# A change to a kernel

A Trainium2 kernel in Tile for eight cores. Each change is traced through the code before it is run; then its result is given, and at the end why.

## The inputs

From the reference program:

~~~python
kernel_name = 'mk_perceiver_d1_seqx_r4_82156e'
~~~

The reference program's inputs, by name, type and shape, before any split over the cores:

~~~text
x: bfloat16 [64, 32, 256]
ctx_1024: bfloat16 [64, 257, 256]
L0_xattn_Wk: bfloat16 [256, 256]
L0_xattn_Wv: bfloat16 [256, 256]
L0_xattn_bv: bfloat16 [256]
L0_xattn_Wq: bfloat16 [256, 256]
L0_xattn_bq: bfloat16 [256]
L0_xattn_Wo: bfloat16 [256, 256]
L0_xattn_bo: bfloat16 [256]
L0_attn_w_qkv: bfloat16 [256, 3072]
L0_attn_w_gate: bfloat16 [256, 1024]
L0_attn_w_out: bfloat16 [1024, 256]
L0_ffn_gate_w: bfloat16 [8, 256]
L0_ffn_w1: bfloat16 [8, 1024, 256]
L0_ffn_w2: bfloat16 [8, 256, 1024]
L0_ffn_w3: bfloat16 [8, 1024, 256]
~~~

## The kernel

This version passes the check below.

~~~python
import numpy as np
import ml_dtypes
from concourse import mybir
from concourse.libnrt import PhysicalAddress
from concourse.replica_groups import get_dma_mask_from_physical, logical_to_physical_core_id
BF = mybir.dt.bfloat16
F32 = mybir.dt.float32
U32 = mybir.dt.uint32
ACT = mybir.ActivationFunctionType
OP = mybir.AluOpType
AX = mybir.AxisListType
GROUPS = [list(range(8))]
ALL = ("core_a", "core_b", "hbm")
EPS = 1e-5
CAP = 128
def input_shard_spec():
    return {
        "x": (ALL, None, None),
        "ctx_1024": (ALL, None, None),
        "L0_ffn_w1": (ALL, None, None),
        "L0_ffn_w2": (ALL, None, None),
        "L0_ffn_w3": (ALL, None, None),
    }
def _constants():
    p = np.arange(128)
    eye = (p[:, None] == p[None, :])
    batch_of = (p[:, None] // 32 == np.arange(4)[None, :])
    causal = (p[:, None] // 32 == p[None, :] // 32) & (p[:, None] <= p[None, :])
    before = p[:, None] < p[None, :]
    slots = np.broadcast_to(np.arange(1, 2 * CAP + 1)[None, :], (128, 2 * CAP))
    experts = np.broadcast_to(np.arange(8)[None, :], (128, 8))
    early = np.concatenate([eye, batch_of], axis=1)
    late = np.concatenate([causal, before, np.ones((128, 128)), slots, experts], axis=1)
    return early.astype(ml_dtypes.bfloat16), late.astype(ml_dtypes.bfloat16)
def kernel(tc, ins, outs):
    nc = tc.nc
    pe, dve, act, pool = nc.tensor, nc.vector, nc.scalar, nc.gpsimd
    out = outs[0]
    early_np, late_np = _constants()
    early_d = nc.inline_tensor(early_np, name="early_consts")
    late_d = nc.inline_tensor(late_np, name="late_consts")
    with tc.sbuf_pool(name="sb", bufs=1) as sb, \
            tc.sbuf_pool(name="wk", bufs=2) as wk, \
            tc.psum_pool(name="ps", bufs=6) as ps, \
            tc.psum_pool(name="pt", bufs=2) as pt, \
            tc.manual_schedule(engines={mybir.EngineType.PE, mybir.EngineType.Activation, mybir.EngineType.DVE}):
        def bank(name):
            return ps.tile([128, 512], F32, name=name, tag="mm")
        def tbank(name):
            return pt.tile([128, 1024], BF, name=name, tag="tp")
        early = sb.tile([128, 132], BF, name="early")
        late = sb.tile([128, 3 * 128 + 2 * CAP + 8], BF, name="late")
        xin = sb.tile([128, 2, 256], BF, name="xin")
        wq = sb.tile([128, 2, 256], BF, name="wq")
        wk_ = sb.tile([128, 2, 256], BF, name="wkx")
        wv = sb.tile([128, 2, 256], BF, name="wv")
        wo = sb.tile([128, 2, 256], BF, name="wo")
        rows = sb.tile([1, 3, 256], BF, name="rows")
        ctx = [sb.tile([128, 4, 2, 256], BF, name=f"ctx{t}") for t in range(2)]
        cl = [sb.tile([4, 256], BF, name=f"cl{t}") for t in range(2)]
        gw = sb.tile([8, 256], BF, name="gw")
        wqkv = [sb.tile([128, 2, 1024], BF, name=f"wqkv{c}") for c in range(3)]
        wgate = sb.tile([128, 2, 1024], BF, name="wgate")
        wout = sb.tile([128, 8, 256], BF, name="wout")
        w1 = sb.tile([128, 8, 256], BF, name="w1")
        w3 = sb.tile([128, 8, 256], BF, name="w3")
        w2 = sb.tile([128, 2, 1024], BF, name="w2")
        def two(ap):
            return ap.rearrange("(a p) d -> p a d", p=128)
        ld = nc.sync.dma_start
        def load_ctx(b, q):
            q(out=ctx[b // 4][:, b % 4], in_=ins["ctx_1024"][b, 0:256, :].rearrange("(k p) d -> p k d", p=128))
        sc = act.dma_start
        ld(out=xin[:], in_=two(ins["x"][:].rearrange("b t d -> (b t) d")))
        sc(out=early[:], in_=early_d[:])
        ld(out=wq[:], in_=two(ins["L0_xattn_Wq"][:]))
        sc(out=wk_[:], in_=two(ins["L0_xattn_Wk"][:]))
        load_ctx(0, ld)
        sc(out=rows[:, 0, :], in_=ins["L0_xattn_bq"][:].unsqueeze(0))
        load_ctx(1, ld)
        for t in range(2):
            sc(out=cl[t][:], in_=ins["ctx_1024"][4 * t:4 * t + 4, 256, :])
        load_ctx(2, ld)
        load_ctx(3, sc)
        ld(out=wo[:], in_=two(ins["L0_xattn_Wo"][:]))
        ld(out=wv[:], in_=two(ins["L0_xattn_Wv"][:]))
        ld(out=rows[:, 1, :], in_=ins["L0_xattn_bv"][:].unsqueeze(0))
        ld(out=rows[:, 2, :], in_=ins["L0_xattn_bo"][:].unsqueeze(0))
        for b in range(4, 8):
            load_ctx(b, ld)
        for c in range(2):
            ld(out=wqkv[c][:], in_=two(ins["L0_attn_w_qkv"][:, 1024 * c:1024 * c + 1024]))
        ld(out=late[:], in_=late_d[:])
        ld(out=wqkv[2][:], in_=two(ins["L0_attn_w_qkv"][:, 2048:3072]))
        ld(out=wgate[:], in_=two(ins["L0_attn_w_gate"][:]))
        ld(out=gw[:], in_=ins["L0_ffn_gate_w"][:])
        ld(out=wout[:], in_=two(ins["L0_attn_w_out"][:]))
        ld(out=w1[:], in_=two(ins["L0_ffn_w1"][0]))
        ld(out=w3[:], in_=two(ins["L0_ffn_w3"][0]))
        ld(out=w2[:], in_=two(ins["L0_ffn_w2"][0]))
        ident = early[:, 0:128]
        batch_of = early[:, 128:132]
        causal = late[:, 0:128]
        before = late[:, 128:256]
        ones = late[:, 256:384]
        slots = late[:, 384:384 + 2 * CAP]
        experts = late[:, 384 + 2 * CAP:]
        causal4 = causal.unsqueeze(1).to_broadcast([128, 4, 128])
        warm = sb.tile([128, 512], BF, name="warm")
        dve.memset(warm[:], 0.0)
        one_row = sb.tile([1, 128], BF, name="one_row")
        dve.memset(one_row[:], 1.0)
        neg_half = sb.tile([128, 1], F32, name="neg_half")
        dve.memset(neg_half[:], -0.5)
        vv = sb.tile([128, 2, 16, 65], BF, name="vv")
        dve.memset(vv[:, :, :, 64:65], 1.0)
        everys = [sb.tile([128, 8, 2, 128], BF, name=f"every{dh}") for dh in range(2)]
        identf = sb.tile([128, 128], F32, name="identf")
        def keep_warm(n, rhs):
            wp = bank("warm_ps")
            for i in range(n):
                pe.matmul(wp[:], warm[:, 0:128], rhs, start=True, stop=True)
        def stats(src, tag):
            mv = sb.tile([128, 2], F32, name=f"mv_{tag}")
            rs = sb.tile([128, 1], F32, name=f"rs_{tag}")
            st = sb.tile([128, 6], F32, name=f"st_{tag}")
            dve.bn_stats(st[:], src)
            dve.bn_aggr(mv[:], st[:])
            dve.tensor_scalar(rs[:], mv[:, 1:2], EPS, None, op0=OP.add)
            pool.tensor_tensor(rs[:], rs[:], neg_half[:], op=OP.pow)
            return mv, rs
        def normalize(dst, src, mv, rs):
            dve.tensor_scalar(dst, src, mv[:, 0:1], rs[:], op0=OP.subtract, op1=OP.mult)
        def transpose_tok(src, dst, tag, copy):
            tb = tbank(f"tb_{tag}")
            for h in range(2):
                pe.transpose(tb[:, h * 128:h * 128 + 128], src[:, h * 128:h * 128 + 128], ident)
            copy(dst, tb[:, 0:256].rearrange("p (h t) -> p h t", h=2))
        amat = sb.tile([128, 2, 256], BF, name="amat")
        mmat = sb.tile([128, 2, 256], BF, name="mmat")
        woT = sb.tile([128, 2, 256], BF, name="woT")
        qb = sb.tile([128, 2], F32, name="qb")
        crow = sb.tile([1, 256], BF, name="crow")
        cb = sb.tile([128, 256], BF, name="cb")
        cols = sb.tile([128, 4], BF, name="cols")
        xc = sb.tile([128, 2, 256], F32, name="xc")
        x1 = sb.tile([128, 2, 256], F32, name="x1")
        x2 = sb.tile([128, 2, 256], F32, name="x2")
        ctxT = [sb.tile([128, 2, 4, 257], BF, name=f"ctxT{t}") for t in range(2)]
        xnT = [sb.tile([128, 2, 128], BF, name=f"xnT{t}") for t in range(2)]
        qT = [sb.tile([128, 2, 128], BF, name=f"qT{t}") for t in range(2)]
        pr = [sb.tile([128, 257], BF, name=f"pr{t}") for t in range(2)]
        pl = [sb.tile([128, 4], BF, name=f"pl{t}") for t in range(2)]
        sm = [sb.tile([128, 1], F32, name=f"sm{t}") for t in range(2)]
        rc = [sb.tile([128, 1], F32, name=f"rc{t}") for t in range(2)]
        pT = [sb.tile([128, 2, 128], BF, name=f"pT{t}") for t in range(2)]
        plT = [sb.tile([4, 128], BF, name=f"plT{t}") for t in range(2)]
        oT = [sb.tile([128, 2, 128], BF, name=f"oT{t}") for t in range(2)]
        def fold_qk():
            amat_ps = bank("amat_ps")
            for dh in range(2):
                for eh in range(2):
                    pe.matmul(amat_ps[:, dh * 256:dh * 256 + 256], wq[:, eh, dh * 128:dh * 128 + 128], wk_[:, eh, :], start=(eh == 0), stop=(eh == 1))
            act.copy(amat[:], amat_ps[:].rearrange("p (a d) -> p a d", a=2))
        def bias_cols(j):
            col_ps = bank(f"col_ps{j}")
            for eh in range(2):
                pe.matmul(col_ps[:, eh:eh + 1], rows[0:1, j, eh * 128:eh * 128 + 128], one_row[0:1, 0:1], start=True, stop=True)
            act.copy(cols[:, 2 * j:2 * j + 2], col_ps[:, 0:2])
        def fold_bq():
            qb_ps = bank("qb_ps")
            for dh in range(2):
                for eh in range(2):
                    pe.matmul(qb_ps[:, dh:dh + 1], wk_[:, eh, dh * 128:dh * 128 + 128], cols[:, eh:eh + 1], start=(eh == 0), stop=(eh == 1))
            act.copy(qb[:], qb_ps[:, 0:2])
        def transpose_wo():
            tb = tbank("woT")
            for eh in range(2):
                for fh in range(2):
                    pe.transpose(tb[:, eh * 256 + fh * 128:eh * 256 + fh * 128 + 128], wo[:, fh, eh * 128:eh * 128 + 128], ident)
            act.copy(woT[:], tb[:, 0:512].rearrange("p (a d) -> p a d", a=2))
        def fold_vo():
            mmat_ps = bank("mmat_ps")
            for dh in range(2):
                for eh in range(2):
                    pe.matmul(mmat_ps[:, dh * 256:dh * 256 + 256], wv[:, eh, dh * 128:dh * 128 + 128], woT[:, eh, :], start=(eh == 0), stop=(eh == 1))
            act.copy(mmat[:], mmat_ps[:].rearrange("p (a d) -> p a d", a=2))
            crow_ps = bank("crow_ps")
            for eh in range(2):
                pe.matmul(crow_ps[0:1, 0:256], cols[:, 2 + eh:3 + eh], woT[:, eh, :], start=(eh == 0), stop=False)
            pe.matmul(crow_ps[0:1, 0:256], one_row[0:1, 0:1], rows[0:1, 2, :], start=False, stop=True)
            act.copy(crow[:], crow_ps[0:1, 0:256])
        def bias_rows():
            cb_ps = bank("cb_ps")
            pe.matmul(cb_ps[:, 0:256], one_row[0:1, :], crow[:], start=True, stop=True)
            act.copy(cb[:], cb_ps[:, 0:256])
            for t in range(2):
                pool.tensor_tensor(xc[:, t], xin[:, t], cb[:], op=OP.add)
        def queries(t):
            q_ps = bank(f"q_ps{t}")
            for oh in range(2):
                for dh in range(2):
                    pe.matmul(q_ps[:, oh * 128:oh * 128 + 128], amat[:, dh, oh * 128:oh * 128 + 128], xnT[t][:, dh, :], start=(dh == 0), stop=(dh == 1))
            for oh in range(2):
                dve.tensor_scalar(qT[t][:, oh, :], q_ps[:, oh * 128:oh * 128 + 128], qb[:, oh:oh + 1], 1.0 / 16.0, op0=OP.add, op1=OP.mult)
        def last_keys():
            tb = tbank("clT")
            for t in range(2):
                for dh in range(2):
                    pe.transpose(tb[:, (t * 2 + dh) * 4:(t * 2 + dh) * 4 + 4], cl[t][:, dh * 128:dh * 128 + 128], ident[0:4, 0:4])
            for t in range(2):
                act.copy(ctxT[t][:, :, :, 256], tb[:, t * 8:t * 8 + 8].rearrange("p (h b) -> p h b", h=2))
        def context(t, b2):
            tb = tbank(f"ctxT{t}{b2}")
            tv = tb[:].rearrange("p (h b k) -> p h b k", h=2, b=2)
            for bi in range(2):
                for kt in range(2):
                    for dh in range(2):
                        pe.transpose(tv[:, dh, bi, kt * 128:kt * 128 + 128], ctx[t][:, 2 * b2 + bi, kt, dh * 128:dh * 128 + 128], ident)
            for dh in range(2):
                eng = dve.tensor_copy if dh == 0 else act.copy
                eng(ctxT[t][:, dh, 2 * b2:2 * b2 + 2, 0:256], tv[:, dh])
        def softmax(t):
            sp = bank(f"s_ps{t}")
            for b in range(4):
                for dh in range(2):
                    pe.matmul(sp[32 * b:32 * b + 32, 0:257], qT[t][:, dh, 32 * b:32 * b + 32], ctxT[t][:, dh, b, :], start=(dh == 0), stop=(dh == 1), tile_position=(0, 32 * b))
            nm = wk.tile([128, 1], F32, name=f"nm{t}", tag=f"nm{t}")
            dve.tensor_reduce(nm[:], sp[:, 0:257], axis=AX.X, op=OP.max, negate=True)
            act.activation(pr[t][:], sp[:, 0:257], ACT.Exp, bias=nm[:], scale=1.0, accum_out=sm[t][:])
            dve.tensor_tensor(pl[t][:], batch_of, pr[t][:, 256:257].to_broadcast([128, 4]), op=OP.mult)
            dve.reciprocal(rc[t][:], sm[t][:])
        def probs(t):
            tb = tbank(f"pT{t}")
            for kt in range(2):
                pe.transpose(tb[:, kt * 128:kt * 128 + 128], pr[t][:, kt * 128:kt * 128 + 128], ident)
            pe.transpose(tb[0:4, 256:384], pl[t][:], ident)
            dve.tensor_copy(pT[t][:], tb[:, 0:256].rearrange("p (k t) -> p k t", k=2))
            act.copy(plT[t][:], tb[0:4, 256:384])
        def gather(t):
            o_ps = bank(f"o_ps{t}")
            for dh in range(2):
                pe.matmul(o_ps[:, dh * 128:dh * 128 + 128], cl[t][:, dh * 128:dh * 128 + 128], plT[t][:], start=True, stop=False, skip_group_check=True)
                for b in range(4):
                    for kt in range(2):
                        pe.matmul(o_ps[:, dh * 128 + 32 * b:dh * 128 + 32 * b + 32], ctx[t][:, b, kt, dh * 128:dh * 128 + 128], pT[t][:, kt, 32 * b:32 * b + 32], start=False, stop=(kt == 1), skip_group_check=True)
            act.copy(oT[t][:], o_ps[:, 0:256].rearrange("p (h t) -> p h t", h=2))
        def project(t):
            a_ps = bank(f"a_ps{t}")
            for dh in range(2):
                pe.matmul(a_ps[:, 0:256], oT[t][:, dh, :], mmat[:, dh, :], start=(dh == 0), stop=(dh == 1))
            dve.scalar_tensor_tensor(x1[:, t], a_ps[:, 0:256], rc[t][:], xc[:, t], op0=OP.mult, op1=OP.add)
        gg = sb.tile([128, 2, 16, 64], BF, name="gg")
        xbT = [sb.tile([128, 2, 128], BF, name=f"xbT{t}") for t in range(2)]
        qk = [sb.tile([128, 8, 2, 128], BF, name=f"qk{t}") for t in range(2)]
        og = [sb.tile([128, 16, 64], BF, name=f"og{t}") for t in range(2)]
        ogT = [sb.tile([128, 8, 128], BF, name=f"ogT{t}") for t in range(2)]
        ams = {}
        def features(t, j2):
            f_ps = bank(f"f_ps{t}{j2}")
            for ji in range(2):
                j = 2 * j2 + ji
                for s in range(2):
                    for dh in range(2):
                        pe.matmul(f_ps[:, (2 * ji + s) * 128:(2 * ji + s) * 128 + 128], wqkv[s][:, dh, j * 128:j * 128 + 128], xbT[t][:, dh, :], start=(dh == 0), stop=(dh == 1))
            ex = wk.tile([128, 512], BF, name=f"ex{t}{j2}", tag="ex", bufs=4)
            act.activation(ex[:], f_ps[:], ACT.Exp)
            dve.tensor_scalar(ex[:], ex[:], 1.0, None, op0=OP.min)
            dve.scalar_tensor_tensor(qk[t][:, 2 * j2:2 * j2 + 2].rearrange("p j s t -> p (j s t)"), f_ps[:], 1.0, ex[:], op0=OP.add, op1=OP.max)
        def values(t, c):
            v_ps = bank(f"v_ps{t}{c}")
            for dh in range(2):
                pe.matmul(v_ps[:], xbT[t][:, dh, :], wqkv[2][:, dh, 512 * c:512 * c + 512], start=(dh == 0), stop=(dh == 1))
            act.copy(vv[:, t, 8 * c:8 * c + 8, 0:64], v_ps[:].rearrange("p (h d) -> p h d", h=8))
        def gates(t, c):
            g_ps = bank(f"g_ps{t}{c}")
            for dh in range(2):
                pe.matmul(g_ps[:], xbT[t][:, dh, :], wgate[:, dh, 512 * c:512 * c + 512], start=(dh == 0), stop=(dh == 1))
            act.activation(gg[:, t, 8 * c:8 * c + 8, :], g_ps[:].rearrange("p (h d) -> p h d", h=8), ACT.Tanh, scale=0.5)
        def scores(t, g):
            ats = [bank(f"at_ps{t}{g}{q}") for q in range(2)]
            for q in range(2):
                for i in range(4):
                    j = 4 * g + i
                    pe.matmul(ats[q][:, i * 128:i * 128 + 128], qk[t][64 * q:64 * q + 64, j, 1, :], qk[t][64 * q:64 * q + 64, j, 0, :], start=True, stop=True)
                am = wk.tile([128, 4, 128], BF, name=f"am{t}{g}{q}", tag=f"am{q}", bufs=2)
                dve.tensor_tensor(am[:], ats[q][:].rearrange("p (h t) -> p h t", h=4), causal4, op=OP.mult)
                ams[t, g, q] = am
        def mix(t, g):
            ogv = og[t][:].rearrange("p (g i q) d -> p g q i d", g=2, q=2)
            ggv = gg[:, t].rearrange("p (g i q) d -> p g q i d", g=2, q=2)
            nvs = []
            for q in range(2):
                n_ps = bank(f"n_ps{t}{g}{q}")
                nv = n_ps[:, 0:260].rearrange("p (h d) -> p h d", h=4)
                for i in range(4):
                    pe.matmul(nv[:, i, :], ams[t, g, q][:, i, :], vv[:, t, 8 * g + 2 * i + q, :], start=True, stop=True)
                nvs.append(nv)
            for q in range(2):
                nv = nvs[q]
                dn = wk.tile([128, 4], F32, name=f"dn{t}{g}{q}", tag="dn")
                dve.tensor_scalar(dn[:], nv[:, :, 64], 2.0, 2e-6, op0=OP.mult, op1=OP.add)
                og1 = wk.tile([128, 4, 64], BF, name=f"og1{t}{g}{q}", tag="og1")
                dve.scalar_tensor_tensor(og1[:], ggv[:, g, q], 1.0, nv[:, :, 0:64], op0=OP.add, op1=OP.mult)
                rd = wk.tile([128, 4], F32, name=f"rd{t}{g}{q}", tag="rd")
                dve.reciprocal(rd[:], dn[:])
                pool.tensor_tensor(ogv[:, g, q], og1[:], rd[:].unsqueeze(2).to_broadcast([128, 4, 64]), op=OP.mult)
        def flip(t, half):
            ogf = og[t][:].rearrange("p h d -> p (h d)")
            tb = tbank(f"ogT{t}{half}")
            for kt in range(4):
                pe.transpose(tb[:, kt * 128:kt * 128 + 128], ogf[:, (4 * half + kt) * 128:(4 * half + kt) * 128 + 128], ident)
            act.copy(ogT[t][:, 4 * half:4 * half + 4], tb[:, 0:512].rearrange("p (k t) -> p k t", k=4))
        def output(t):
            y_ps = bank(f"y_ps{t}")
            for kt in range(8):
                pe.matmul(y_ps[:, 0:256], ogT[t][:, kt, :], wout[:, kt, :], start=(kt == 0), stop=(kt == 7))
            dve.tensor_tensor(x2[:, t], x1[:, t], y_ps[:, 0:256], op=OP.add)
        gcT = sb.tile([128, 2, 8], F32, name="gcT")
        def router_weights():
            gsum = sb.tile([8, 1], F32, name="gsum")
            dve.tensor_reduce(gsum[:], gw[:], axis=AX.X, op=OP.add)
            dve.tensor_scalar(gsum[:], gsum[:], 1.0 / 256.0, None, op0=OP.mult)
            gcen = sb.tile([8, 256], F32, name="gcen")
            dve.tensor_scalar(gcen[:], gw[:], gsum[:], None, op0=OP.subtract)
            g_ps = bank("gcT_ps")
            for dh in range(2):
                pe.transpose(g_ps[:, dh * 8:dh * 8 + 8], gcen[:, dh * 128:dh * 128 + 128], identf[0:8, 0:8])
            act.copy(gcT[:], g_ps[:, 0:16].rearrange("p (h e) -> p h e", h=2))
        m8 = sb.tile([128, 2, 8], F32, name="m8")
        i8 = sb.tile([128, 2, 8], U32, name="i8")
        oh = sb.tile([128, 2, 2, 8], F32, name="oh")
        mask = sb.tile([128, 2, 8], BF, name="mask")
        posm = sb.tile([128, 2, 8], F32, name="posm")
        xh = sb.tile([128, 2, 256], BF, name="xh")
        pick = sb.tile([128, 2, 8, CAP], BF, name="pick")
        cstats = {}
        def router_scores(t):
            xt_ps = bank(f"xt_ps{t}")
            for h in range(2):
                pe.transpose(xt_ps[:, h * 128:h * 128 + 128], x2[:, t, h * 128:h * 128 + 128], identf[:])
            rT = wk.tile([128, 2, 128], F32, name=f"rT{t}", tag="rT")
            act.copy(rT[:], xt_ps[:, 0:256].rearrange("p (k t) -> p k t", k=2))
            cstats[t] = stats(x2[:, t], f"c{t}")
            sc_ps = bank(f"sc_ps{t}")
            for h in range(2):
                pe.matmul(sc_ps[:, 0:8], rT[:, h, :], gcT[:, h, :], start=(h == 0), stop=(h == 1))
            dve.max(m8[:, t], sc_ps[:, 0:8])
            dve.max_index(i8[:, t], m8[:, t], sc_ps[:, 0:8])
        def router_slots(t):
            fi = wk.tile([128, 2], F32, name=f"fi{t}", tag="fi")
            dve.tensor_copy(fi[:], i8[:, t, 0:2])
            dve.tensor_tensor(oh[:, t], experts.unsqueeze(1).to_broadcast([128, 2, 8]), fi[:].unsqueeze(2).to_broadcast([128, 2, 8]), op=OP.is_equal)
            dve.tensor_tensor(mask[:, t], oh[:, t, 0], oh[:, t, 1], op=OP.add)
            pos_ps = bank(f"pos_ps{t}")
            if t == 1:
                pe.matmul(pos_ps[:, 0:8], ones, mask[:, 0], start=True, stop=False)
            pe.matmul(pos_ps[:, 0:8], before, mask[:, t], start=(t == 0), stop=True)
            normalize(xh[:, t], x2[:, t], *cstats[t])
            dve.scalar_tensor_tensor(posm[:, t], pos_ps[:, 0:8], 1.0, mask[:, t], op0=OP.add, op1=OP.mult)
        def picks(t, h):
            dve.tensor_tensor(pick[:, t, :, 64 * h:64 * h + 64], slots[:, 64 * h:64 * h + 64].unsqueeze(1).to_broadcast([128, 8, 64]), posm[:, t].unsqueeze(2).to_broadcast([128, 8, 64]), op=OP.is_equal)
        w1T = sb.tile([128, 2, 8, 128], BF, name="w1T")
        w3T = sb.tile([128, 2, 8, 128], BF, name="w3T")
        w2T = sb.tile([128, 8, 256], BF, name="w2T")
        def up_weights(k, dh):
            src, dst = ((w1, w1T), (w3, w3T))[k]
            tb = tbank("wT")
            for ht in range(8):
                pe.transpose(tb[:, ht * 128:ht * 128 + 128], src[:, ht, dh * 128:dh * 128 + 128], ident)
            act.copy(dst[:, dh], tb[:].rearrange("p (a b) -> p a b", a=8))
        def down_weights(dh):
            tb = tbank("w2T")
            for ht in range(8):
                pe.transpose(tb[:, ht * 128:ht * 128 + 128], w2[:, dh, ht * 128:ht * 128 + 128], ident)
            act.copy(w2T[:, :, dh * 128:dh * 128 + 128], tb[:].rearrange("p (a b) -> p a b", a=8))
        keep_warm(8, warm[:])
        ln = {}
        for t in range(2):
            ln[t] = stats(xin[:, t], f"a{t}")
        fold_qk()
        dve.tensor_copy(identf[:], ident)
        for t in range(2):
            xn = sb.tile([128, 256], BF, name=f"xn{t}")
            normalize(xn[:], xin[:, t], *ln[t])
            transpose_tok(xn, xnT[t][:], f"xn{t}", dve.tensor_copy)
        bias_cols(0)
        fold_bq()
        context(0, 0)
        queries(0)
        last_keys()
        context(0, 1)
        softmax(0)
        queries(1)
        transpose_wo()
        bias_cols(1)
        context(1, 0)
        probs(0)
        fold_vo()
        context(1, 1)
        gather(0)
        softmax(1)
        bias_rows()
        project(0)
        probs(1)
        def ln_apply(t):
            xb = sb.tile([128, 256], BF, name=f"xb{t}")
            normalize(xb[:], x1[:, t], *ln[t])
            transpose_tok(xb, xbT[t][:], f"xb{t}", dve.tensor_copy)
        ln[0] = stats(x1[:, 0], "b0")
        gather(1)
        project(1)
        ln_apply(0)
        ln[1] = stats(x1[:, 1], "b1")
        features(0, 0)
        features(0, 1)
        ln_apply(1)
        values(0, 0)
        features(0, 2)
        features(0, 3)
        scores(0, 0)
        features(1, 0)
        gates(0, 0)
        features(1, 1)
        values(1, 0)
        mix(0, 0)
        values(0, 1)
        scores(0, 1)
        features(1, 2)
        gates(0, 1)
        features(1, 3)
        scores(1, 0)
        flip(0, 0)
        mix(0, 1)
        gates(1, 0)
        values(1, 1)
        mix(1, 0)
        scores(1, 1)
        flip(0, 1)
        gates(1, 1)
        output(0)
        mix(1, 1)
        router_weights()
        router_scores(0)
        flip(1, 0)
        up_weights(0, 0)
        flip(1, 1)
        router_slots(0)
        output(1)
        picks(0, 0)
        up_weights(0, 1)
        router_scores(1)
        up_weights(1, 0)
        picks(0, 1)
        router_slots(1)
        up_weights(1, 1)
        picks(1, 0)
        recvs = []
        for h in range(2):
            send = sb.tile([128, 8, 2, 64], BF, name=f"send{h}")
            recv = sb.tile([128, 8, 2, 64], BF, name=f"recv{h}")
            for dh in range(2):
                d_ps = bank(f"d_ps{h}{dh}")
                for t in range(2):
                    pe.matmul(d_ps[:], xh[:, t, dh * 128:dh * 128 + 128], pick[:, t, :, 64 * h:64 * h + 64], start=(t == 0), stop=(t == 1))
                eng = dve.tensor_copy if dh == 0 else act.copy
                eng(send[:, :, dh, :], d_ps[:].rearrange("p (e c) -> p e c", e=8))
            sendf = send[:].rearrange("p e h c -> p e (h c)")
            recvf = recv[:].rearrange("p e h c -> p e (h c)")
            with tc.collective(replica_groups=GROUPS, shared_outs=[recvf], sems=1, stream=f"disp{h}") as cc:
                inc = cc.remote_dma_broadcast_einops(recvf, sendf, remote_sem=cc.sems[0], rearrange="R p S f -> S p R f")
                cc.wait_inc(cc.sems[0], inc, acquire=[recvf])
            recvs.append(recv)
            if h == 0:
                picks(1, 1)
        down_weights(0)
        down_weights(1)
        keep_warm(6, pick[:, 1, 0:4, :])
        wt = sb.tile([128, 2, 4], F32, name="wt")
        comb = sb.tile([128, 2, 8], F32, name="comb")
        dve.tensor_tensor(wt[:, :, 0], m8[:, :, 1], m8[:, :, 0], op=OP.subtract)
        for t in range(2):
            dve.tensor_tensor(wt[:, t, 0:1], wt[:, t, 0:1], cstats[t][1][:], op=OP.mult)
        act.activation(wt[:, :, 1], wt[:, :, 0], ACT.Exp)
        dve.tensor_scalar(wt[:, :, 0], wt[:, :, 1], 1.0, None, op0=OP.add)
        dve.reciprocal(wt[:, :, 2], wt[:, :, 0])
        dve.tensor_tensor(wt[:, :, 3], wt[:, :, 2], wt[:, :, 1], op=OP.mult)
        dve.tensor_tensor(oh[:], oh[:], wt[:, :, 2:4].unsqueeze(3).to_broadcast([128, 2, 2, 8]), op=OP.mult)
        dve.tensor_tensor(comb[:], oh[:, :, 0], oh[:, :, 1], op=OP.add)
        silu_ready = sb.tile([128, 1], F32, name="silu_ready")
        act.activation(silu_ready[:], wt[:, 0, 2:3], ACT.Silu)
        pwT = sb.tile([CAP, 8, 2, 128], BF, name="pwT")
        def scatter_weights(t):
            tb = tbank(f"pwT{t}")
            pw = wk.tile([128, 8, CAP], BF, name=f"pw{t}", tag="pw")
            for g in range(2):
                dve.tensor_tensor(pw[:, 4 * g:4 * g + 4], pick[:, t, 4 * g:4 * g + 4], comb[:, t, 4 * g:4 * g + 4].unsqueeze(2).to_broadcast([128, 4, CAP]), op=OP.mult)
            for e in range(8):
                pe.transpose(tb[:, e * 128:e * 128 + 128], pw[:, e], ident)
            act.copy(pwT[:, :, t, :], tb[:].rearrange("p (e t) -> p e t", e=8))
        for dh in range(2):
            dve.memset(everys[dh][:], 0.0)
        hT = sb.tile([128, 8, 8, CAP], BF, name="hT")
        for half in range(2):
            for ht in range(8):
                h1 = bank(f"h1{half}{ht}")
                h3 = bank(f"h3{half}{ht}")
                for wT, hp in ((w1T, h1), (w3T, h3)):
                    for dh in range(2):
                        pe.matmul(hp[:], wT[:, dh, ht, :], recvs[half][:, :, dh, :], start=(dh == 0), stop=(dh == 1))
                sl = wk.tile([128, 512], BF, name=f"sl{half}{ht}", tag="sl", bufs=3)
                act.activation(sl[:], h1[:], ACT.Silu)
                dve.tensor_tensor(hT[:, ht, :, 64 * half:64 * half + 64], sl[:].rearrange("p (r c) -> p r c", r=8), h3[:].rearrange("p (r c) -> p r c", r=8), op=OP.mult)
                if half == 1 and ht in (1, 4):
                    scatter_weights(ht // 3)
        yrecvs = []
        ysends = []
        for dh in range(2):
            ysend = sb.tile([CAP, 8, 128], BF, name=f"ysend{dh}")
            yrecv = sb.tile([CAP, 8, 128], BF, name=f"yrecv{dh}")
            yrecvs.append(yrecv)
            for r4 in range(2):
                yp = bank(f"yp{dh}{r4}")
                for r in range(4 * r4, 4 * r4 + 4):
                    for ht in range(8):
                        pe.matmul(yp[:, (r % 4) * 128:(r % 4) * 128 + 128], hT[:, ht, r, :], w2T[:, ht, dh * 128:dh * 128 + 128], start=(ht == 0), stop=(ht == 7))
                for j in range(2):
                    eng = dve.tensor_copy if j == 0 else act.copy
                    eng(ysend[:, 4 * r4 + 2 * j:4 * r4 + 2 * j + 2], yp[:, j * 256:j * 256 + 256].rearrange("p (r d) -> p r d", r=2))
            with tc.collective(replica_groups=GROUPS, shared_outs=[yrecv[:]], sems=1, stream=f"back{dh}") as cc:
                inc = cc.remote_dma_broadcast_einops(yrecv[:], ysend[:], remote_sem=cc.sems[0], rearrange="R p S f -> S p R f")
                cc.wait_inc(cc.sems[0], inc, acquire=[yrecv[:]])
        ov = out[:].rearrange("b q d -> (b q) d").rearrange("(r t p) d -> p r t d", r=8, t=2)
        for dh in range(2):
            if dh == 1:
                keep_warm(6, ysend[:, 4:8, :])
            res = sb.tile([128, 2, 128], BF, name=f"res{dh}")
            every = everys[dh]
            for t in range(2):
                r_ps = bank(f"r_ps{t}{dh}")
                for e in range(8):
                    pe.matmul(r_ps[:, 0:128], pwT[:, e, t, :], yrecvs[dh][:, e, :], start=(e == 0), stop=(e == 7))
                dve.tensor_tensor(res[:, t, :], x2[:, t, dh * 128:dh * 128 + 128], r_ps[:, 0:128], op=OP.add)
            nc.scalar.dma_start(out=ov[:, 0, :, dh * 128:dh * 128 + 128], in_=res[:])
            with tc.collective(replica_groups=GROUPS, shared_outs=[every[:]], sems=1, stream=f"rows{dh}") as cc:
                for arm in tc.SwitchCoreId([mybir.EngineType.Pool], n=512):
                    rank = arm.logical % 8
                    root = arm.logical - rank
                    arrivals = 0
                    for r in range(1, 8):
                        src = logical_to_physical_core_id(root + r, arm.node_id_4)
                        dst = logical_to_physical_core_id(root, arm.node_id_4)
                        engines = get_dma_mask_from_physical(src, dst)
                        arrivals += bin(engines).count("1")
                        if r == rank:
                            pa = PhysicalAddress.from_phys(dst)
                            cc.remote_dma(every[:, rank], res[:], remote_sem=cc.sems[0], pid=pa.pnc, routing_id=pa.rid, dma_engine_mask=engines)
                    if rank == 0:
                        cc.wait_entry_barrier(synchronizes=[every[:]])
                        cc.wait_inc(cc.sems[0], arrivals, acquire=[every[:]])
            for t in range(2):
                nc.sync.dma_start(out=ov[:, 1:8, t, dh * 128:dh * 128 + 128], in_=every[:, 1:8, t, :])
~~~

## The check

Each version is built for the chip and then run in the instruction-level simulator with its race detector on. The run must end, and the outputs must be finite and agree with the reference within bounds. A version can fail by a data race, a semaphore race, a deadlock, NaN or inf, wrong values, a read of memory that it has not written, or a refusal by the build. The simulator fills memory that was never written with NaN and refuses most reads of bytes that still belong to an earlier tile. Tile gives a tile its slot at its first write; tiles of one tag take their slots in the order in which the code first writes them, while other ready work may be reordered; a deadlock over slots is found when the kernel is built. The race detector takes semaphore waits and drains, with what follows from them, as order. Queue order serves between TensorE's matmuls and transposes, except in the row-tile case below; on another engine it does not order a compute instruction's write after an earlier compute instruction's read, whatever the distance. It also counts as data races, when nothing orders them, two engines on one PSUM bank and 32-partition quadrant, reads included; two matmuls from different row tiles of one tiling mode into one bank and quadrant; and two Pool instructions in which different Q7 cores both read or both write the same 16 partitions, the cores being counted from each operand's start partition. A wait on an engine's compute instruction covers its earlier compute instructions. Most reads of SBUF or PSUM bytes last written under another tensor's name are refused, padding included.

## Change 1, to the kernel above

~~~diff
--- before.py
+++ after.py
@@ -41,8 +41,8 @@
     late_d = nc.inline_tensor(late_np, name="late_consts")
     with tc.sbuf_pool(name="sb", bufs=1) as sb, \
             tc.sbuf_pool(name="wk", bufs=2) as wk, \
-            tc.psum_pool(name="ps", bufs=6) as ps, \
-            tc.psum_pool(name="pt", bufs=2) as pt, \
+            tc.psum_pool(name="ps", bufs=5) as ps, \
+            tc.psum_pool(name="pt", bufs=3) as pt, \
             tc.manual_schedule(engines={mybir.EngineType.PE, mybir.EngineType.Activation, mybir.EngineType.DVE}):
         def bank(name):
             return ps.tile([128, 512], F32, name=name, tag="mm")
@@ -73,27 +73,27 @@
         sc = act.dma_start
         ld(out=xin[:], in_=two(ins["x"][:].rearrange("b t d -> (b t) d")))
         sc(out=early[:], in_=early_d[:])
+        load_ctx(0, ld)
+        load_ctx(1, sc)
         ld(out=wq[:], in_=two(ins["L0_xattn_Wq"][:]))
         sc(out=wk_[:], in_=two(ins["L0_xattn_Wk"][:]))
-        load_ctx(0, ld)
-        sc(out=rows[:, 0, :], in_=ins["L0_xattn_bq"][:].unsqueeze(0))
-        load_ctx(1, ld)
+        ld(out=rows[:, 0, :], in_=ins["L0_xattn_bq"][:].unsqueeze(0))
+        load_ctx(2, ld)
+        load_ctx(3, ld)
         for t in range(2):
-            sc(out=cl[t][:], in_=ins["ctx_1024"][4 * t:4 * t + 4, 256, :])
-        load_ctx(2, ld)
-        load_ctx(3, sc)
-        ld(out=wo[:], in_=two(ins["L0_xattn_Wo"][:]))
-        ld(out=wv[:], in_=two(ins["L0_xattn_Wv"][:]))
-        ld(out=rows[:, 1, :], in_=ins["L0_xattn_bv"][:].unsqueeze(0))
-        ld(out=rows[:, 2, :], in_=ins["L0_xattn_bo"][:].unsqueeze(0))
+            ld(out=cl[t][:], in_=ins["ctx_1024"][4 * t:4 * t + 4, 256, :])
         for b in range(4, 8):
             load_ctx(b, ld)
+        ld(out=wo[:], in_=two(ins["L0_xattn_Wo"][:]))
+        ld(out=rows[:, 1, :], in_=ins["L0_xattn_bv"][:].unsqueeze(0))
+        ld(out=wv[:], in_=two(ins["L0_xattn_Wv"][:]))
+        ld(out=rows[:, 2, :], in_=ins["L0_xattn_bo"][:].unsqueeze(0))
+        ld(out=gw[:], in_=ins["L0_ffn_gate_w"][:])
         for c in range(2):
             ld(out=wqkv[c][:], in_=two(ins["L0_attn_w_qkv"][:, 1024 * c:1024 * c + 1024]))
-        ld(out=late[:], in_=late_d[:])
         ld(out=wqkv[2][:], in_=two(ins["L0_attn_w_qkv"][:, 2048:3072]))
         ld(out=wgate[:], in_=two(ins["L0_attn_w_gate"][:]))
-        ld(out=gw[:], in_=ins["L0_ffn_gate_w"][:])
+        ld(out=late[:], in_=late_d[:])
         ld(out=wout[:], in_=two(ins["L0_attn_w_out"][:]))
         ld(out=w1[:], in_=two(ins["L0_ffn_w1"][0]))
         ld(out=w3[:], in_=two(ins["L0_ffn_w3"][0]))
@@ -185,6 +185,7 @@
                 for eh in range(2):
                     pe.matmul(mmat_ps[:, dh * 256:dh * 256 + 256], wv[:, eh, dh * 128:dh * 128 + 128], woT[:, eh, :], start=(eh == 0), stop=(eh == 1))
             act.copy(mmat[:], mmat_ps[:].rearrange("p (a d) -> p a d", a=2))
+        def fold_bias():
             crow_ps = bank("crow_ps")
             for eh in range(2):
                 pe.matmul(crow_ps[0:1, 0:256], cols[:, 2 + eh:3 + eh], woT[:, eh, :], start=(eh == 0), stop=False)
@@ -228,6 +229,7 @@
             nm = wk.tile([128, 1], F32, name=f"nm{t}", tag=f"nm{t}")
             dve.tensor_reduce(nm[:], sp[:, 0:257], axis=AX.X, op=OP.max, negate=True)
             act.activation(pr[t][:], sp[:, 0:257], ACT.Exp, bias=nm[:], scale=1.0, accum_out=sm[t][:])
+        def last_probs(t):
             dve.tensor_tensor(pl[t][:], batch_of, pr[t][:, 256:257].to_broadcast([128, 4]), op=OP.mult)
             dve.reciprocal(rc[t][:], sm[t][:])
         def probs(t):
@@ -256,6 +258,7 @@
         og = [sb.tile([128, 16, 64], BF, name=f"og{t}") for t in range(2)]
         ogT = [sb.tile([128, 8, 128], BF, name=f"ogT{t}") for t in range(2)]
         ams = {}
+        exs = {}
         def features(t, j2):
             f_ps = bank(f"f_ps{t}{j2}")
             for ji in range(2):
@@ -265,6 +268,9 @@
                         pe.matmul(f_ps[:, (2 * ji + s) * 128:(2 * ji + s) * 128 + 128], wqkv[s][:, dh, j * 128:j * 128 + 128], xbT[t][:, dh, :], start=(dh == 0), stop=(dh == 1))
             ex = wk.tile([128, 512], BF, name=f"ex{t}{j2}", tag="ex", bufs=4)
             act.activation(ex[:], f_ps[:], ACT.Exp)
+            exs[t, j2] = ex, f_ps
+        def elu(t, j2):
+            ex, f_ps = exs[t, j2]
             dve.tensor_scalar(ex[:], ex[:], 1.0, None, op0=OP.min)
             dve.scalar_tensor_tensor(qk[t][:, 2 * j2:2 * j2 + 2].rearrange("p j s t -> p (j s t)"), f_ps[:], 1.0, ex[:], op0=OP.add, op1=OP.max)
         def values(t, c):
@@ -311,11 +317,14 @@
             for kt in range(4):
                 pe.transpose(tb[:, kt * 128:kt * 128 + 128], ogf[:, (4 * half + kt) * 128:(4 * half + kt) * 128 + 128], ident)
             act.copy(ogT[t][:, 4 * half:4 * half + 4], tb[:, 0:512].rearrange("p (k t) -> p k t", k=4))
-        def output(t):
-            y_ps = bank(f"y_ps{t}")
-            for kt in range(8):
-                pe.matmul(y_ps[:, 0:256], ogT[t][:, kt, :], wout[:, kt, :], start=(kt == 0), stop=(kt == 7))
-            dve.tensor_tensor(x2[:, t], x1[:, t], y_ps[:, 0:256], op=OP.add)
+        y_ps = {}
+        def output(t, half):
+            if half == 0:
+                y_ps[t] = bank(f"y_ps{t}")
+            for kt in range(4 * half, 4 * half + 4):
+                pe.matmul(y_ps[t][:, 0:256], ogT[t][:, kt, :], wout[:, kt, :], start=(kt == 0), stop=(kt == 7))
+        def residual(t):
+            dve.tensor_tensor(x2[:, t], x1[:, t], y_ps[t][:, 0:256], op=OP.add)
         gcT = sb.tile([128, 2, 8], F32, name="gcT")
         def router_weights():
             gsum = sb.tile([8, 1], F32, name="gsum")
@@ -348,9 +357,7 @@
             dve.max(m8[:, t], sc_ps[:, 0:8])
             dve.max_index(i8[:, t], m8[:, t], sc_ps[:, 0:8])
         def router_slots(t):
-            fi = wk.tile([128, 2], F32, name=f"fi{t}", tag="fi")
-            dve.tensor_copy(fi[:], i8[:, t, 0:2])
-            dve.tensor_tensor(oh[:, t], experts.unsqueeze(1).to_broadcast([128, 2, 8]), fi[:].unsqueeze(2).to_broadcast([128, 2, 8]), op=OP.is_equal)
+            dve.tensor_tensor(oh[:, t], experts.unsqueeze(1).to_broadcast([128, 2, 8]), i8[:, t, 0:2].unsqueeze(2).to_broadcast([128, 2, 8]), op=OP.is_equal)
             dve.tensor_tensor(mask[:, t], oh[:, t, 0], oh[:, t, 1], op=OP.add)
             pos_ps = bank(f"pos_ps{t}")
             if t == 1:
@@ -374,86 +381,105 @@
             for ht in range(8):
                 pe.transpose(tb[:, ht * 128:ht * 128 + 128], w2[:, dh, ht * 128:ht * 128 + 128], ident)
             act.copy(w2T[:, :, dh * 128:dh * 128 + 128], tb[:].rearrange("p (a b) -> p a b", a=8))
-        keep_warm(8, warm[:])
+        start_exp = sb.tile([128, 1], BF, name="start_exp")
+        act.activation(start_exp[:], warm[:, 0:1], ACT.Exp)
+        keep_warm(7, warm[:])
         ln = {}
         for t in range(2):
             ln[t] = stats(xin[:, t], f"a{t}")
-        fold_qk()
-        dve.tensor_copy(identf[:], ident)
-        for t in range(2):
+        def ln_in(t):
             xn = sb.tile([128, 256], BF, name=f"xn{t}")
             normalize(xn[:], xin[:, t], *ln[t])
             transpose_tok(xn, xnT[t][:], f"xn{t}", dve.tensor_copy)
+        xb = [sb.tile([128, 256], BF, name=f"xb{t}") for t in range(2)]
+        def ln_mid(t):
+            transpose_tok(xb[t], xbT[t][:], f"xb{t}", dve.tensor_copy)
+        ln_in(0)
+        context(0, 0)
+        fold_qk()
+        ln_in(1)
         bias_cols(0)
         fold_bq()
-        context(0, 0)
+        dve.tensor_copy(identf[:], ident)
         queries(0)
+        context(0, 1)
         last_keys()
-        context(0, 1)
         softmax(0)
         queries(1)
+        context(1, 0)
+        last_probs(0)
         transpose_wo()
+        context(1, 1)
+        probs(0)
+        softmax(1)
         bias_cols(1)
-        context(1, 0)
-        probs(0)
         fold_vo()
-        context(1, 1)
+        fold_bias()
         gather(0)
-        softmax(1)
+        last_probs(1)
+        probs(1)
         bias_rows()
         project(0)
-        probs(1)
-        def ln_apply(t):
-            xb = sb.tile([128, 256], BF, name=f"xb{t}")
-            normalize(xb[:], x1[:, t], *ln[t])
-            transpose_tok(xb, xbT[t][:], f"xb{t}", dve.tensor_copy)
         ln[0] = stats(x1[:, 0], "b0")
         gather(1)
+        normalize(xb[0][:], x1[:, 0], *ln[0])
         project(1)
-        ln_apply(0)
+        ln_mid(0)
         ln[1] = stats(x1[:, 1], "b1")
         features(0, 0)
         features(0, 1)
-        ln_apply(1)
+        elu(0, 0)
+        normalize(xb[1][:], x1[:, 1], *ln[1])
         values(0, 0)
+        ln_mid(1)
+        elu(0, 1)
         features(0, 2)
         features(0, 3)
         scores(0, 0)
         features(1, 0)
+        elu(0, 2)
+        elu(0, 3)
         gates(0, 0)
         features(1, 1)
+        elu(1, 0)
+        mix(0, 0)
+        elu(1, 1)
         values(1, 0)
-        mix(0, 0)
+        scores(0, 1)
         values(0, 1)
-        scores(0, 1)
         features(1, 2)
+        scores(1, 0)
         gates(0, 1)
         features(1, 3)
-        scores(1, 0)
+        elu(1, 2)
         flip(0, 0)
         mix(0, 1)
+        elu(1, 3)
         gates(1, 0)
+        output(0, 0)
+        mix(1, 0)
+        router_weights()
         values(1, 1)
-        mix(1, 0)
         scores(1, 1)
+        gates(1, 1)
         flip(0, 1)
-        gates(1, 1)
-        output(0)
+        output(0, 1)
+        up_weights(0, 0)
+        flip(1, 0)
         mix(1, 1)
-        router_weights()
+        residual(0)
+        output(1, 0)
         router_scores(0)
-        flip(1, 0)
-        up_weights(0, 0)
+        up_weights(0, 1)
         flip(1, 1)
         router_slots(0)
-        output(1)
+        output(1, 1)
+        residual(1)
         picks(0, 0)
-        up_weights(0, 1)
+        up_weights(1, 0)
         router_scores(1)
-        up_weights(1, 0)
-        picks(0, 1)
+        up_weights(1, 1)
         router_slots(1)
-        up_weights(1, 1)
         picks(1, 0)
         recvs = []
         for h in range(2):
@@ -473,30 +499,29 @@
             recvs.append(recv)
             if h == 0:
                 picks(1, 1)
-        down_weights(0)
-        down_weights(1)
-        keep_warm(6, pick[:, 1, 0:4, :])
         wt = sb.tile([128, 2, 4], F32, name="wt")
         comb = sb.tile([128, 2, 8], F32, name="comb")
         dve.tensor_tensor(wt[:, :, 0], m8[:, :, 1], m8[:, :, 0], op=OP.subtract)
         for t in range(2):
             dve.tensor_tensor(wt[:, t, 0:1], wt[:, t, 0:1], cstats[t][1][:], op=OP.mult)
         act.activation(wt[:, :, 1], wt[:, :, 0], ACT.Exp)
+        down_weights(0)
+        silu_ready = sb.tile([128, 1], F32, name="silu_ready")
+        act.activation(silu_ready[:], wt[:, 0, 1:2], ACT.Silu)
         dve.tensor_scalar(wt[:, :, 0], wt[:, :, 1], 1.0, None, op0=OP.add)
         dve.reciprocal(wt[:, :, 2], wt[:, :, 0])
         dve.tensor_tensor(wt[:, :, 3], wt[:, :, 2], wt[:, :, 1], op=OP.mult)
         dve.tensor_tensor(oh[:], oh[:], wt[:, :, 2:4].unsqueeze(3).to_broadcast([128, 2, 2, 8]), op=OP.mult)
         dve.tensor_tensor(comb[:], oh[:, :, 0], oh[:, :, 1], op=OP.add)
-        silu_ready = sb.tile([128, 1], F32, name="silu_ready")
-        act.activation(silu_ready[:], wt[:, 0, 2:3], ACT.Silu)
+        keep_warm(4, pick[:, 1, 0:4, :])
         pwT = sb.tile([CAP, 8, 2, 128], BF, name="pwT")
+        pw = sb.tile([128, 2, 8, CAP], BF, name="pw")
+        def weigh(t, g):
+            dve.tensor_tensor(pw[:, t, 4 * g:4 * g + 4], pick[:, t, 4 * g:4 * g + 4], comb[:, t, 4 * g:4 * g + 4].unsqueeze(2).to_broadcast([128, 4, CAP]), op=OP.mult)
         def scatter_weights(t):
             tb = tbank(f"pwT{t}")
-            pw = wk.tile([128, 8, CAP], BF, name=f"pw{t}", tag="pw")
-            for g in range(2):
-                dve.tensor_tensor(pw[:, 4 * g:4 * g + 4], pick[:, t, 4 * g:4 * g + 4], comb[:, t, 4 * g:4 * g + 4].unsqueeze(2).to_broadcast([128, 4, CAP]), op=OP.mult)
             for e in range(8):
-                pe.transpose(tb[:, e * 128:e * 128 + 128], pw[:, e], ident)
+                pe.transpose(tb[:, e * 128:e * 128 + 128], pw[:, t, e], ident)
             act.copy(pwT[:, :, t, :], tb[:].rearrange("p (e t) -> p e t", e=8))
         for dh in range(2):
             dve.memset(everys[dh][:], 0.0)
@@ -511,8 +536,14 @@
                 sl = wk.tile([128, 512], BF, name=f"sl{half}{ht}", tag="sl", bufs=3)
                 act.activation(sl[:], h1[:], ACT.Silu)
                 dve.tensor_tensor(hT[:, ht, :, 64 * half:64 * half + 64], sl[:].rearrange("p (r c) -> p r c", r=8), h3[:].rearrange("p (r c) -> p r c", r=8), op=OP.mult)
-                if half == 1 and ht in (1, 4):
-                    scatter_weights(ht // 3)
+                if half == 0 and ht in (2, 3, 4, 5):
+                    weigh((ht - 2) // 2, ht % 2)
+                if half == 0 and ht == 4:
+                    down_weights(1)
+                if half == 0 and ht == 7:
+                    scatter_weights(0)
+                if half == 1 and ht == 0:
+                    scatter_weights(1)
         yrecvs = []
         ysends = []
         for dh in range(2):
~~~

### Trace

1. Hunks in order.
   - Pools: `ps` 6 to 5 banks, `pt` 2 to 3.
   - Loads: same tiles, new order and new queue for some (`rows[:, 0, :]`, `cl`, `load_ctx(1)` and others).
   - `fold_vo` split, giving `fold_bias` (`crow_ps`).
   - `softmax` split, giving `last_probs` (`pl`, `rc`).
   - `features` split, giving `elu`, with `exs` holding `ex` and `f_ps`.
   - `output(t)` becomes `output(t, half)` plus `residual(t)`; `y_ps` stays live between calls.
   - `router_slots`: `fi` removed, `i8` (U32) read directly by `is_equal`.
   - Call sequence: `start_exp` added, `ln_in`/`ln_mid`, `keep_warm(7)`, calls reordered and some removed.
   - After dispatch: `down_weights`, `silu_ready` and `keep_warm(4)` moved; `pw` becomes one `sb` tile with `weigh`.
   - FFN loop: `weigh`, `down_weights(1)` and `scatter_weights` placed by `half` and `ht`.

2. PSUM space. 5 + 3 = 8 tiles. A `bank` is 512 x 4 = 2048 B and a `tbank` 1024 x 2 = 2048 B, so eight banks of 2 KiB, which is all of PSUM. It fits.

3. Loads. The set of loads before and after: `xin`, `early`, `ctx` 0 to 7, `wq`, `wk_`, `rows` 0 to 2, `cl` 0 and 1, `wo`, `wv`, `gw`, `wqkv` 0 to 2, `wgate`, `late`, `wout`, `w1`, `w3`, `w2`. Each is still loaded once. Their consumers get Tile's waits, so a later arrival only delays.

4. Can five `mm` slots deadlock now that `f_ps` and `y_ps` live longer? Counting live tiles in code order:
   - Through `project(1)` each bank's readers stand inside its own function.
   - `features(0,0)`, `features(0,1)`: 2 live; `elu(0,0)` leaves 1; `values(0,0)` reaches 2; `elu(0,1)` leaves 0.
   - `features(0,2)`, `features(0,3)`: 2; `scores(0,0)` takes two: 4; back to 2; `features(1,0)`: 3; `elu(0,2)`, `elu(0,3)`: 1.
   - `gates(0,0)` 2, `features(1,1)` 2, `elu(1,0)` 1, `mix(0,0)` 3, `elu(1,1)` 0.
   - `features(1,2)` 1, `scores(1,0)` 3, `gates(0,1)` 2, `features(1,3)` 2, `elu(1,2)` 1, `mix(0,1)` 3, `elu(1,3)` 0.
   - `output(0,0)` 1, `mix(1,0)` 3, `scores(1,1)` 3, `mix(1,1)` 3, `residual(0)` 0.
   - `output(1,0)` 1, `router_scores(0)` at most 3, `router_slots(0)` 2, `residual(1)` 0.
   The peak is 4, below 5. Slot order by strict rotation also has to hold: when `features(1,0)` is written, the fifth tile back is `v_ps00`, already copied. At `mix(0,0)`'s second bank the fifth tile back is `at_ps001`, whose readers came before. While `y_ps0` is open, strict rotation could land on its bank before `residual(0)`, since more than five tiles follow it. The pool allocates from free slots, so with at most 3 live there is a free one. No cycle.

5. Other tags. `ex` has 4 slots and at most 3 live (`02`, `03`, `10`). `am{q}` has 2: `scores(1,0)` comes after `mix(0,0)` has read the first, and `scores(1,1)` after `mix(0,1)` has read the second. `tp` tiles are written and copied within one function. All close.

6. Are producers before consumers in the reordered calls? `scores(0,0)` needs `qk[0]` j 0 to 3: `elu(0,0)`, `elu(0,1)` precede. `scores(0,1)`: `elu(0,2)`, `elu(0,3)` precede. `scores(1,0)`: `elu(1,0)`, `elu(1,1)`. `scores(1,1)`: `elu(1,2)`, `elu(1,3)`. `mix(0,1)`: `values(0,1)`, `gates(0,1)`. `mix(1,0)`: `values(1,0)`, `gates(1,0)`. `mix(1,1)`: `values(1,1)`, `gates(1,1)`. `flip` follows the matching `mix`, and `output(t, half)` follows the matching `flip`. `probs(t)` follows `last_probs(t)`, and `project(0)` follows `bias_rows` and `last_probs(0)`. `fold_bias` follows `bias_cols(1)` and `transpose_wo`. `router_weights` precedes `router_scores(0)` and follows the `identf` copy. All in order.

7. Does the split `y_ps` group survive? `start=(kt == 0)` occurs only in half 0 and `stop=(kt == 7)` in half 1. Other groups' starts fall in other banks, and the Trainium skill says `first_mm` clears only the bank that holds the output. The sum holds.

8. `is_equal` with a BF16 `experts` and U32 `i8`. The Trainium skill says VectorE converts integer operands to FP32, exact below 2^24; the indices are 0 to 7. Both inputs are in SBUF and start at partition 0. It closes as far as the lines show.

9. `pick` halves. `picks(t, h)` writes `pick[:, t, :, 64 * h:64 * h + 64]`, so full coverage needs four calls. Before the change: `picks(0, 0)`, `picks(0, 1)`, `picks(1, 0)`, and `picks(1, 1)` in the loop under `if h == 0`. After it: the diff removes `-        picks(0, 1)`, and no added line brings it back. Is it in lines outside the hunks? The hunk at old 374 ends with offset +26 and the next begins 473 to 499, also +26, so the loop in between is unchanged. `picks` itself lies between hunks with offset +7 at both ends, also unchanged. Three calls remain: (0,0), (1,0), (1,1).

10. Who reads `pick[:, 0, :, 64:128]`? In the dispatch loop at h = 1, t = 0: `pe.matmul(d_ps[:], xh[:, t, ...], pick[:, t, :, 64 * h:64 * h + 64], start=(t == 0), ...)`. At h = 0 it reads columns 0 to 63, written by `picks(0, 0)` and `picks(1, 0)`. At h = 1 it reads columns 64 to 127 of t = 0, which nothing wrote under any name: `pick` is an `sb` tile with its own name in a pool of one buffer, and no memset covers it. Later `weigh(0, g)` reads the same bytes across all of CAP.

11. What results? The bytes are never-written SBUF, which the simulator fills with NaN. The matmul consumes them, so the first event is the read of unwritten memory; a NaN in `d_ps10` and in `send1` would be its consequence.

12. The rest, briefly. `weigh` at half 0, ht 2 to 5 gives (0,0), (0,1), (1,0), (1,1); `scatter_weights(0)` at ht 7 and `scatter_weights(1)` at half 1, ht 0 follow. `pw` takes 2 x 8 x 128 x 2 = 4096 B, the same as the old two-slot tag. `down_weights(1)` precedes the `yp` matmuls. `silu_ready` reads `wt[:, 0, 1:2]`, written by the Exp before it. `start_exp` reads `warm`, memset earlier. The collectives are untouched.

13. Weighing. Slots, group flags and order all close. The lost `picks(0, 1)` is certain on every schedule and on every core: the second dispatch half reads a quarter of `pick` that was never written. The forecast is a failure by reading unwritten memory, with NaN as the neighbouring way in which it could be reported.

Verdict before the run: it reads memory that it has not written, or goes out of bounds (chance of passing: 3 in 100).

### Result

The version read memory that it had not written, or went out of bounds.

~~~text
concourse.bass_interp.WorkerFailure: Worker process crashed during simulation: 1 (exit code 1), 2 (exit code 1), 3 (exit code 1), 4 (exit code 1), 5 (exit code 1), 6 (exit code 1), 7 (exit code 1), 8 (exit code 1)
Worker 1 raised RuntimeError: Attempt to read data for sbuf tensor pick_215 (id: 80) accessed memory that's uninitialized
(The other workers' errors are in this exception's `raised`, and on stderr.)
~~~

## Trying a fix

Steps 9 and 10 found this. The message's `pick_215` is the `pick` tile whose `pick[:, 0, :, 64:128]` lost its only writer with `picks(0, 1)`. The repair restores that call before `router_slots(1)`, where `posm[:, 0]` is ready and the dispatch loop still lies ahead.

~~~diff
--- before.py
+++ after.py
@@ -480,4 +480,5 @@
         router_scores(1)
         up_weights(1, 1)
+        picks(0, 1)
         router_slots(1)
         picks(1, 0)
~~~

All four quarters of `pick` then have a writer before the dispatch matmuls, `keep_warm` and `weigh` read them. The call takes no new tile or PSUM bank and reads only `slots` and `posm[:, 0]`, both ready. The other split helpers are each called for every index. What remains is a fault that the first one hid, in the moved FFN work or in the exchanges after dispatch; their producers precede their readers, so a pass is likely. Chance of passing: 91 in 100.

The patched version passed the check.

The run confirms that restoring `picks(0, 1)` cures the fault: the missing one-hot values are computed, and the rest of the change passes with them; the patched version was not run on a chip. The patch gives up no part of the change beyond the deletion that was the fault. The place under `if h == 0`, beside `picks(1, 1)`, also precedes the second dispatch in the code.

## Why change 1 failed

The rule comes from the check: a version can fail by a read of memory that it has not written. Before the change, four `picks` calls covered the tile, each quarter ahead of the first read of that quarter.

A chip would be harmed too (not run): by the code, the second half's send from token group 0 would be built from whatever bytes lay in SBUF, not from the selection, so the routed rows would be wrong.

The trace in hindsight. The forecast was right. Steps 9 and 10 decided it, and they hold.

Step 4 is false in "Slot order by strict rotation also has to hold", as its own later sentences imply: strict rotation would come back to the bank of `y_ps0` before `residual(0)`, yet the patched version, with the same pool and the same order of banks, builds. Its count of 4 at `scores(0,0)` takes both `ats` tiles from their `bank` calls. A slot is given at the first write, and in code order the multiply of `ats[0]` into `am` stands before the first matmul into `ats[1]`, so the peak in code order is 3. The count errs on the safe side, and the conclusion that five banks suffice holds.

The patched version keeps the five-bank pool and the `i8` operand, so the doubts of steps 4 and 8 are settled for the check.

To carry over. When a change reorders calls that each fill a slice of one tile, list the calls before and after and match the slices written against every later read of the tile, whole or in part.
